# Reworked x-column staging between SP, DVE and ACT (finer load semaphores, double-buffered DRAM scratch, shifted steps), with a new high/low weight split and lookup schedule

A Trainium2 kernel in raw Bass, reviewed for correctness before it was run.

## The reference

~~~python
import numpy as np
import jax
import jax.numpy as jnp
def _softmax(x, axis=-1):
    return jax.nn.softmax(x, axis=axis)
def _gelu(x):
    return jax.nn.gelu(x, approximate=True)
def _silu(x):
    return jax.nn.silu(x)
def _sigmoid(x):
    return jax.nn.sigmoid(x)
def _layernorm(x, axis=-1, eps=1e-05):
    m = jnp.mean(x, axis=axis, keepdims=True)
    v = jnp.var(x, axis=axis, keepdims=True)
    return (x - m) / jnp.sqrt(v + eps)
def _scatter_add(tgt, idx, src, axis=0):
    return tgt.at[idx].add(src)
def _segment_sum(src, seg, n):
    return jax.ops.segment_sum(src, seg, n)
kernel_name = 'mk_dlrm_tower_d1_rec_r8_ad3c55'
def setup_inputs(seed: int=0):
    np.random.seed(seed)
    _w = jnp.asarray
    def _rec_inputs():
        import jax
        import jax.numpy as jnp
        _tk = jax.random.key(seed)
        dense_ctx = jax.random.normal(jax.random.fold_in(_tk, 190), (2048, 16), jnp.float32)
        ids = jnp.stack([jax.random.randint(jax.random.fold_in(_tk, 200 + f), (2048,), 0, v, jnp.int32) for f, v in enumerate([125000, 1250, 1250, 1000, 12500, 1250, 1000, 125000, 12500, 1250, 12500, 125000, 125000, 12500, 12500, 1000, 125000, 125000, 12500, 125000, 12500, 1000, 125000, 12500, 1000, 1250, 12500, 1250, 125000, 12500, 1000, 12500, 1250, 1250, 1000, 12500, 125000, 1000, 1000])], axis=1)
        tbl_0 = 0.05 * jax.random.normal(jax.random.fold_in(_tk, 500 + 0), (125000, 16), jnp.float32)
        tbl_1 = 0.05 * jax.random.normal(jax.random.fold_in(_tk, 500 + 1), (1250, 16), jnp.float32)
        tbl_2 = 0.05 * jax.random.normal(jax.random.fold_in(_tk, 500 + 2), (1250, 16), jnp.float32)
        tbl_3 = 0.05 * jax.random.normal(jax.random.fold_in(_tk, 500 + 3), (1000, 16), jnp.float32)
        tbl_4 = 0.05 * jax.random.normal(jax.random.fold_in(_tk, 500 + 4), (12500, 16), jnp.float32)
        tbl_5 = 0.05 * jax.random.normal(jax.random.fold_in(_tk, 500 + 5), (1250, 16), jnp.float32)
        tbl_6 = 0.05 * jax.random.normal(jax.random.fold_in(_tk, 500 + 6), (1000, 16), jnp.float32)
        tbl_7 = 0.05 * jax.random.normal(jax.random.fold_in(_tk, 500 + 7), (125000, 16), jnp.float32)
        tbl_8 = 0.05 * jax.random.normal(jax.random.fold_in(_tk, 500 + 8), (12500, 16), jnp.float32)
        tbl_9 = 0.05 * jax.random.normal(jax.random.fold_in(_tk, 500 + 9), (1250, 16), jnp.float32)
        tbl_10 = 0.05 * jax.random.normal(jax.random.fold_in(_tk, 500 + 10), (12500, 16), jnp.float32)
        tbl_11 = 0.05 * jax.random.normal(jax.random.fold_in(_tk, 500 + 11), (125000, 16), jnp.float32)
        tbl_12 = 0.05 * jax.random.normal(jax.random.fold_in(_tk, 500 + 12), (125000, 16), jnp.float32)
        tbl_13 = 0.05 * jax.random.normal(jax.random.fold_in(_tk, 500 + 13), (12500, 16), jnp.float32)
        tbl_14 = 0.05 * jax.random.normal(jax.random.fold_in(_tk, 500 + 14), (12500, 16), jnp.float32)
        tbl_15 = 0.05 * jax.random.normal(jax.random.fold_in(_tk, 500 + 15), (1000, 16), jnp.float32)
        tbl_16 = 0.05 * jax.random.normal(jax.random.fold_in(_tk, 500 + 16), (125000, 16), jnp.float32)
        tbl_17 = 0.05 * jax.random.normal(jax.random.fold_in(_tk, 500 + 17), (125000, 16), jnp.float32)
        tbl_18 = 0.05 * jax.random.normal(jax.random.fold_in(_tk, 500 + 18), (12500, 16), jnp.float32)
        tbl_19 = 0.05 * jax.random.normal(jax.random.fold_in(_tk, 500 + 19), (125000, 16), jnp.float32)
        tbl_20 = 0.05 * jax.random.normal(jax.random.fold_in(_tk, 500 + 20), (12500, 16), jnp.float32)
        tbl_21 = 0.05 * jax.random.normal(jax.random.fold_in(_tk, 500 + 21), (1000, 16), jnp.float32)
        tbl_22 = 0.05 * jax.random.normal(jax.random.fold_in(_tk, 500 + 22), (125000, 16), jnp.float32)
        tbl_23 = 0.05 * jax.random.normal(jax.random.fold_in(_tk, 500 + 23), (12500, 16), jnp.float32)
        tbl_24 = 0.05 * jax.random.normal(jax.random.fold_in(_tk, 500 + 24), (1000, 16), jnp.float32)
        tbl_25 = 0.05 * jax.random.normal(jax.random.fold_in(_tk, 500 + 25), (1250, 16), jnp.float32)
        tbl_26 = 0.05 * jax.random.normal(jax.random.fold_in(_tk, 500 + 26), (12500, 16), jnp.float32)
        tbl_27 = 0.05 * jax.random.normal(jax.random.fold_in(_tk, 500 + 27), (1250, 16), jnp.float32)
        tbl_28 = 0.05 * jax.random.normal(jax.random.fold_in(_tk, 500 + 28), (125000, 16), jnp.float32)
        tbl_29 = 0.05 * jax.random.normal(jax.random.fold_in(_tk, 500 + 29), (12500, 16), jnp.float32)
        tbl_30 = 0.05 * jax.random.normal(jax.random.fold_in(_tk, 500 + 30), (1000, 16), jnp.float32)
        tbl_31 = 0.05 * jax.random.normal(jax.random.fold_in(_tk, 500 + 31), (12500, 16), jnp.float32)
        tbl_32 = 0.05 * jax.random.normal(jax.random.fold_in(_tk, 500 + 32), (1250, 16), jnp.float32)
        tbl_33 = 0.05 * jax.random.normal(jax.random.fold_in(_tk, 500 + 33), (1250, 16), jnp.float32)
        tbl_34 = 0.05 * jax.random.normal(jax.random.fold_in(_tk, 500 + 34), (1000, 16), jnp.float32)
        tbl_35 = 0.05 * jax.random.normal(jax.random.fold_in(_tk, 500 + 35), (12500, 16), jnp.float32)
        tbl_36 = 0.05 * jax.random.normal(jax.random.fold_in(_tk, 500 + 36), (125000, 16), jnp.float32)
        tbl_37 = 0.05 * jax.random.normal(jax.random.fold_in(_tk, 500 + 37), (1000, 16), jnp.float32)
        tbl_38 = 0.05 * jax.random.normal(jax.random.fold_in(_tk, 500 + 38), (1000, 16), jnp.float32)
        _rk = jax.random.fold_in(_tk, 7)
        W_top1 = 0.0606339 * jax.random.normal(jax.random.fold_in(_tk, 801), (272, 512), jnp.float32)
        W_top2 = 0.0441942 * jax.random.normal(jax.random.fold_in(_tk, 802), (512, 256), jnp.float32)
        W_top3 = 0.0625 * jax.random.normal(jax.random.fold_in(_tk, 803), (256, 1), jnp.float32)
        b_top1 = jnp.zeros((512,), jnp.float32)
        b_top2 = jnp.zeros((256,), jnp.float32)
        return (dense_ctx, ids, tbl_0, tbl_1, tbl_2, tbl_3, tbl_4, tbl_5, tbl_6, tbl_7, tbl_8, tbl_9, tbl_10, tbl_11, tbl_12, tbl_13, tbl_14, tbl_15, tbl_16, tbl_17, tbl_18, tbl_19, tbl_20, tbl_21, tbl_22, tbl_23, tbl_24, tbl_25, tbl_26, tbl_27, tbl_28, tbl_29, tbl_30, tbl_31, tbl_32, tbl_33, tbl_34, tbl_35, tbl_36, tbl_37, tbl_38, W_top1, b_top1, W_top2, b_top2, W_top3)
    dense_ctx, ids, tbl_0, tbl_1, tbl_2, tbl_3, tbl_4, tbl_5, tbl_6, tbl_7, tbl_8, tbl_9, tbl_10, tbl_11, tbl_12, tbl_13, tbl_14, tbl_15, tbl_16, tbl_17, tbl_18, tbl_19, tbl_20, tbl_21, tbl_22, tbl_23, tbl_24, tbl_25, tbl_26, tbl_27, tbl_28, tbl_29, tbl_30, tbl_31, tbl_32, tbl_33, tbl_34, tbl_35, tbl_36, tbl_37, tbl_38, W_top1, b_top1, W_top2, b_top2, W_top3 = _rec_inputs()
    def _L0_rec_setup():
        import jax, jax.numpy as jnp
        import numpy as np
        B, F0, D = (256, 39, 16)
        LAYER_SIZES = [128, 128, 128]
        key = jax.random.key(seed)
        ks = jax.random.split(key, 1 + 2 * len(LAYER_SIZES))
        inputs = jax.random.normal(ks[0], (B, F0, D), dtype=jnp.float32)
        out = {'inputs': inputs}
        field_nums = [F0]
        for i, size in enumerate(LAYER_SIZES):
            fk = field_nums[-1]
            fan_in = F0 * fk
            scale = np.sqrt(2.0 / (fan_in + size)).astype(np.float32)
            out[f'w{i}'] = jax.random.normal(ks[1 + 2 * i], (F0, fk, size), dtype=jnp.float32) * scale
            out[f'b{i}'] = jnp.zeros((size,), dtype=jnp.float32)
            field_nums.append(size // 2)
        return out
    _L0_rec_all = _L0_rec_setup()
    _L0_rec_in = {k: v for k, v in _L0_rec_all.items() if k in ('w0', 'w1', 'w2', 'b0', 'b1', 'b2')}
    del _L0_rec_all
    return {'dense_ctx': dense_ctx, 'ids': ids, 'tbl_0': tbl_0, 'tbl_1': tbl_1, 'tbl_2': tbl_2, 'tbl_3': tbl_3, 'tbl_4': tbl_4, 'tbl_5': tbl_5, 'tbl_6': tbl_6, 'tbl_7': tbl_7, 'tbl_8': tbl_8, 'tbl_9': tbl_9, 'tbl_10': tbl_10, 'tbl_11': tbl_11, 'tbl_12': tbl_12, 'tbl_13': tbl_13, 'tbl_14': tbl_14, 'tbl_15': tbl_15, 'tbl_16': tbl_16, 'tbl_17': tbl_17, 'tbl_18': tbl_18, 'tbl_19': tbl_19, 'tbl_20': tbl_20, 'tbl_21': tbl_21, 'tbl_22': tbl_22, 'tbl_23': tbl_23, 'tbl_24': tbl_24, 'tbl_25': tbl_25, 'tbl_26': tbl_26, 'tbl_27': tbl_27, 'tbl_28': tbl_28, 'tbl_29': tbl_29, 'tbl_30': tbl_30, 'tbl_31': tbl_31, 'tbl_32': tbl_32, 'tbl_33': tbl_33, 'tbl_34': tbl_34, 'tbl_35': tbl_35, 'tbl_36': tbl_36, 'tbl_37': tbl_37, 'tbl_38': tbl_38, 'W_top1': W_top1, 'b_top1': b_top1, 'W_top2': W_top2, 'b_top2': b_top2, 'W_top3': W_top3, 'L0_rec_w0': _L0_rec_in['w0'], 'L0_rec_w1': _L0_rec_in['w1'], 'L0_rec_w2': _L0_rec_in['w2'], 'L0_rec_b0': _L0_rec_in['b0'], 'L0_rec_b1': _L0_rec_in['b1'], 'L0_rec_b2': _L0_rec_in['b2']}
def reference(dense_ctx, ids, tbl_0, tbl_1, tbl_2, tbl_3, tbl_4, tbl_5, tbl_6, tbl_7, tbl_8, tbl_9, tbl_10, tbl_11, tbl_12, tbl_13, tbl_14, tbl_15, tbl_16, tbl_17, tbl_18, tbl_19, tbl_20, tbl_21, tbl_22, tbl_23, tbl_24, tbl_25, tbl_26, tbl_27, tbl_28, tbl_29, tbl_30, tbl_31, tbl_32, tbl_33, tbl_34, tbl_35, tbl_36, tbl_37, tbl_38, W_top1, b_top1, W_top2, b_top2, W_top3, L0_rec_w0, L0_rec_w1, L0_rec_w2, L0_rec_b0, L0_rec_b1, L0_rec_b2):
    import jax
    import jax.numpy as jnp
    def _L0_rec_ref(inputs, w0, w1, w2, b0, b1, b2):
        import jax, jax.numpy as jnp
        import numpy as np
        B, F0, D = (256, 39, 16)
        LAYER_SIZES = [128, 128, 128]
        x0 = inputs
        xk = inputs
        params = [(w0, b0), (w1, b1), (w2, b2)]
        n_layers = len(params)
        direct = []
        for idx, (W, b) in enumerate(params):
            z = jnp.einsum('bhd,bkd,hks->bsd', x0, xk, W) + b[None, :, None]
            z = jax.nn.relu(z)
            if idx != n_layers - 1:
                half = z.shape[1] // 2
                xk = z[:, :half, :]
                direct.append(z[:, half:, :])
            else:
                direct.append(z)
        logit = jnp.sum(jnp.concatenate(direct, axis=1), axis=-1)
        return logit
    e = jnp.stack([tbl_0[ids[:, 0]], tbl_1[ids[:, 1]], tbl_2[ids[:, 2]], tbl_3[ids[:, 3]], tbl_4[ids[:, 4]], tbl_5[ids[:, 5]], tbl_6[ids[:, 6]], tbl_7[ids[:, 7]], tbl_8[ids[:, 8]], tbl_9[ids[:, 9]], tbl_10[ids[:, 10]], tbl_11[ids[:, 11]], tbl_12[ids[:, 12]], tbl_13[ids[:, 13]], tbl_14[ids[:, 14]], tbl_15[ids[:, 15]], tbl_16[ids[:, 16]], tbl_17[ids[:, 17]], tbl_18[ids[:, 18]], tbl_19[ids[:, 19]], tbl_20[ids[:, 20]], tbl_21[ids[:, 21]], tbl_22[ids[:, 22]], tbl_23[ids[:, 23]], tbl_24[ids[:, 24]], tbl_25[ids[:, 25]], tbl_26[ids[:, 26]], tbl_27[ids[:, 27]], tbl_28[ids[:, 28]], tbl_29[ids[:, 29]], tbl_30[ids[:, 30]], tbl_31[ids[:, 31]], tbl_32[ids[:, 32]], tbl_33[ids[:, 33]], tbl_34[ids[:, 34]], tbl_35[ids[:, 35]], tbl_36[ids[:, 36]], tbl_37[ids[:, 37]], tbl_38[ids[:, 38]]], axis=1)
    z = _L0_rec_ref(e, L0_rec_w0, L0_rec_w1, L0_rec_w2, L0_rec_b0, L0_rec_b1, L0_rec_b2)
    z = z.reshape(z.shape[0], -1)
    h = jnp.concatenate([z, dense_ctx], axis=1)
    h = jnp.maximum(h @ W_top1 + b_top1, 0.0)
    h = jnp.maximum(h @ W_top2 + b_top2, 0.0)
    y = h @ W_top3
    return y
_drawn_inputs = setup_inputs
def setup_inputs(seed=0):
    import zlib
    import numpy as np
    out = dict(_drawn_inputs(seed))
    spreads = {'b_top1': (0.0, 2.0),
     'b_top2': (0.0, 2.0),
     'L0_rec_b0': (0.0, 0.345),
     'L0_rec_b1': (0.0, 0.517),
     'L0_rec_b2': (0.0, 0.8)}
    factors = {'tbl_0': 8.0,
     'tbl_1': 8.0,
     'tbl_2': 8.0,
     'tbl_3': 8.0,
     'tbl_4': 8.0,
     'tbl_5': 8.0,
     'tbl_6': 8.0,
     'tbl_7': 8.0,
     'tbl_8': 8.0,
     'tbl_9': 8.0,
     'tbl_10': 8.0,
     'tbl_11': 8.0,
     'tbl_12': 8.0,
     'tbl_13': 8.0,
     'tbl_14': 8.0,
     'tbl_15': 8.0,
     'tbl_16': 8.0,
     'tbl_17': 8.0,
     'tbl_18': 8.0,
     'tbl_19': 8.0,
     'tbl_20': 8.0,
     'tbl_21': 8.0,
     'tbl_22': 8.0,
     'tbl_23': 8.0,
     'tbl_24': 8.0,
     'tbl_25': 8.0,
     'tbl_26': 8.0,
     'tbl_27': 8.0,
     'tbl_28': 8.0,
     'tbl_29': 8.0,
     'tbl_30': 8.0,
     'tbl_31': 8.0,
     'tbl_32': 8.0,
     'tbl_33': 8.0,
     'tbl_34': 8.0,
     'tbl_35': 8.0,
     'tbl_36': 8.0,
     'tbl_37': 8.0,
     'tbl_38': 8.0,
     'L0_rec_w0': 8.0,
     'L0_rec_w1': 6.137,
     'L0_rec_w2': 4.692,
     'dense_ctx': 8.0}
    for name, (base, spread) in spreads.items():
        noise = np.random.default_rng([zlib.crc32(name.encode()), seed]).standard_normal(out[name].shape)
        drawn = base * np.exp(spread * noise) if base else spread * noise
        out[name] = jnp.asarray(drawn.astype(out[name].dtype))
    for name, factor in factors.items():
        out[name] = (out[name] * factor).astype(out[name].dtype)
    return out
~~~

## The kernel before

This version passed the check below.

~~~python
from contextlib import ExitStack
import concourse.bass as bass
from concourse import mybir
FP32 = mybir.dt.float32
FP32R = mybir.dt.float32r
I32 = mybir.dt.int32
ALU = mybir.AluOpType
ACT = mybir.ActivationFunctionType
B, F0, D = 2048, 39, 16
S = 128
HALF = S // 2
U1, U2, DENSE = 512, 256, 16
BT = B // 128
DQ = 4
SLOTS = BT * D // DQ
C = DQ * 128
HG, KG = 5, 4
NB0 = 7
STEPS = 20
PER_IT = 4 * STEPS
RING = 5
LEAD = 3
COPY_AHEAD = 2
SPLIT0, FULL0 = (0, 2, 4, 6), (1, 3, 5)
SPLIT_HG = {1: (0, 1, 3), 2: (0, 1, 3, 4)}
FULL_HG = {n: tuple(hg for hg in range(HG) if hg not in SPLIT_HG[n]) for n in (1, 2)}
MAX_SPLIT = 2
POOL_RESTS = (6, 10, 14, 18)
CHUNKS = [(0, 0, 2, 1), (0, 2, 2, 1), (0, 4, 2, 1), (0, 6, 1, 1)]
for _layer in (1, 2):
    for _kg in range(KG):
        for _hg, _n in ((0, 3), (3, 2)):
            _split = sum(hg in SPLIT_HG[_layer] for hg in range(_hg, _hg + _n))
            CHUNKS.append((_layer, _kg * HG + _hg, _n, _split))
LAST = {0: 3, 1: 11, 2: 19}
FIRST = {0: 0, 1: 4, 2: 12}
SUM_STEP = {0: LAST[0] + RING + 1, 1: LAST[1] + RING + 1, 2: LAST[2] + RING + 1 - STEPS}
PERIOD_START = -(STEPS - 2)
LOOKUP_END = 55
TOP_STEPS = (11, 15, 19)
TOP_DONE = 2 * STEPS + TOP_STEPS[2]
X_STEP = 1
ROWS0 = 3 * F0
X_ROWS = F0 + 3 * NB0
X_LOADS = HG + 1 + NB0
def pool_split(j):
    return 0 if j % STEPS in POOL_RESTS else 1
def has_chunk(t):
    g, layer = t // STEPS, CHUNKS[t % STEPS][0]
    return t >= 0 and layer <= g < SLOTS + layer
def chunks(t):
    return sum(has_chunk(s) for s in range(t + 1))
def replica(s):
    return has_chunk(s) and CHUNKS[s % STEPS][0] > 0 and CHUNKS[s % STEPS][1] % HG == 0
def replicas(t):
    return sum(replica(s) for s in range(t + 1))
def kg_replicas(t, kg):
    return sum(replica(s) and CHUNKS[s % STEPS][1] // HG == kg for s in range(t + 1))
replicas_of = [lambda t, kg=kg: kg_replicas(t, kg) for kg in range(KG)]
def pool_subs(t):
    return sum(has_chunk(s) and pool_split(s) > 0 for s in range(t + 1))
def dve_subs(t):
    return sum(has_chunk(s) and CHUNKS[s % STEPS][3] > pool_split(s)
               for s in range(t + 1))
def column_of(t, layer):
    g, j = t // STEPS, t % STEPS
    if t < 0 or j != SUM_STEP[layer]:
        return None
    c = g - layer - (1 if layer == 2 else 0)
    return c if 0 <= c < SLOTS else None
def sums(t):
    return sum(column_of(s, layer) is not None for s in range(t + 1) for layer in range(3))
def later_sums(t):
    return sum((column_of(s, layer) or 0) % 4 > 0 for s in range(t + 1) for layer in range(3))
def side_use(t):
    g, j = t // STEPS, t % STEPS
    if t < 0:
        return None
    if g + 1 < SLOTS and j == X_STEP:
        return "x"
    if g % 4 == 2 and 1 <= g // 4 <= BT and j in TOP_STEPS:
        return TOP_STEPS.index(j)
    return None
def sides(t):
    return 1 + sum(side_use(s) is not None for s in range(t + 1))
N_LOADS = 5 + len(FULL_HG[1]) + len(FULL_HG[2]) + 5
_known = {}
def count(events, it, j):
    def at(n):
        key = (events, n, j)
        if key not in _known:
            _known[key] = events(PER_IT * n + j)
        return _known[key]
    if isinstance(it, int):
        return at(it)
    assert at(1) > 0
    each = at(2) - at(1)
    assert all(at(n) == at(1) + (n - 1) * each for n in range(2, BT - 1))
    return it * each + (at(1) - each)
def wait(engine, sem, value):
    if not isinstance(value, int) or value > 0:
        engine.wait_ge(sem, value)
def build(nc, ids, tables, dense_t, w0a, w0b, w1, w2, biases, wt1, wt2, wt3, bt1, bt2,
          ident_dram, out):
    ctx = ExitStack()
    with ctx:
        def sb(name, shape, dt=FP32):
            return ctx.enter_context(nc.sbuf_tensor(name, shape, dt))
        def sem(name):
            return ctx.enter_context(nc.semaphore(name))
        ids_sb = sb("ids_sb", [128, F0], I32)
        emb = sb("emb", [128, F0 * D])
        emb_now = sb("emb_now", [128, 2, F0, D])
        x_t = sb("x_t", [2 * F0, C])
        x_rep = sb("x_rep", [128, 4, HG, C])
        x_rep0 = sb("x_rep0", [128, C])
        x_rot = sb("x_rot", [128, NB0, C])
        prod = sb("prod", [128, RING, 3, C])
        prod_h = sb("prod_h", [128, RING, MAX_SPLIT, C], FP32R)
        prod_l = sb("prod_l", [128, RING, MAX_SPLIT, C], FP32R)
        w0h = sb("w0h", [128, len(SPLIT0), S], FP32R)
        w0l = sb("w0l", [128, len(SPLIT0), S], FP32R)
        w0f = sb("w0f", [128, len(FULL0), S])
        wh = {n: sb(f"w{n}h", [128, KG, len(SPLIT_HG[n]), S], FP32R) for n in (1, 2)}
        wl = {n: sb(f"w{n}l", [128, KG, len(SPLIT_HG[n]), S], FP32R) for n in (1, 2)}
        wf = {n: sb(f"w{n}f", [128, KG, len(FULL_HG[n]), S]) for n in (1, 2)}
        ident = sb("ident", [128, 128])
        bias = sb("bias", [128, 3])
        r = {n: sb(f"r{n}", [128, C]) for n in range(3)}
        xk_rep = sb("xk_rep", [128, KG, C])
        half_sum = sb("half_sum", [128, 2, 128])
        dim_sum = sb("dim_sum", [128, 128])
        acc = {n: sb(f"acc{n}", [128, 128]) for n in range(3)}
        logits = {n: sb(f"logits{n}", [128, 128]) for n in range(3)}
        wt1_sb = sb("wt1_sb", [128, 3, U1])
        wt2_sb = sb("wt2_sb", [128, U1 // 128, U2])
        wt3_sb = sb("wt3_sb", [128, U2 // 128])
        bt1_sb = sb("bt1_sb", [128, U1 // 128])
        bt2_sb = sb("bt2_sb", [128, U2 // 128])
        h1 = sb("h1", [128, U1 // 128, 128])
        h2 = sb("h2", [128, U2 // 128, 128])
        y_sb = sb("y_sb", [1, 128])
        z = [ctx.enter_context(nc.psum_tensor(f"z{n}", [128, C], FP32)) for n in range(3)]
        rep = ctx.enter_context(nc.psum_tensor("rep", [128, 4, C], FP32))
        side = ctx.enter_context(nc.psum_tensor("side", [128, C], FP32))
        stage1 = prod[:, 0:2].rearrange("p r t c -> p (r t c)")[:, 0:KG * HG * S]
        stage2 = prod[:, 2:4].rearrange("p r t c -> p (r t c)")[:, 0:KG * HG * S]
        stage = {1: stage1.rearrange("p (k h s) -> p k h s", k=KG, h=HG),
                 2: stage2.rearrange("p (k h s) -> p k h s", k=KG, h=HG)}
        stage0 = x_rep[:, 3].rearrange("p t c -> p (t c)")
        stage0a = stage0[:, 0:NB0 * S].rearrange("p (t s) -> p t s", s=S)
        stage0b = stage0[:, NB0 * S:2 * NB0 * S].rearrange("p (t s) -> p t s", s=S)
        scratch = nc.dram_tensor("scratch", (X_ROWS, C), FP32, kind="Internal").ap()
        scratch_k = {n: nc.dram_tensor(f"scratch_k{n}", (HALF, C), FP32, kind="Internal").ap() for n in range(2)}
        ident_in = sem("ident_in")
        weights_in = sem("weights_in")
        w0_sum = sem("w0_sum")
        wh_ready = sem("wh_ready")
        wl_ready = sem("wl_ready")
        ids_in = sem("ids_in")
        gathered = sem("gathered")
        emb_moved = sem("emb_moved")
        x_out = sem("x_out")
        x_in = sem("x_in")
        pads = sem("pads")
        dense_in = sem("dense_in")
        copied = sem("copied")
        multiplied = sem("multiplied")
        rounded = sem("rounded")
        low_dve = sem("low_dve")
        low_pool = sem("low_pool")
        contracted = sem("contracted")
        side_ready = sem("side_ready")
        side_read = sem("side_read")
        layer_read = sem("layer_read")
        xk_out = {n: sem(f"xk_out{n}") for n in range(2)}
        xk_in = [sem(f"xk_in{kg}") for kg in range(KG)]
        summed = sem("summed")
        halved = sem("halved")
        quartered = sem("quartered")
        y_free = sem("y_free")
        block = ctx.enter_context(nc.Block())
        def each_iteration(engine, body):
            body(0, range(PER_IT))
            with engine.Fori(1, BT - 1) as it:
                body(it, range(PER_IT))
            body(BT - 1, range(PER_IT))
            body(BT, range(3 * STEPS + LEAD))
        def absolute(it, j):
            return PER_IT * (it if isinstance(it, int) else 1) + j
        @block.sync
        def _(sp):
            def values(*counts):
                return [c if isinstance(c, int) else sp.snap(c) for c in counts]
            def x_to_scratch(it, q):
                sp.wait_ge(side_read, count(sides, it, q * STEPS + X_STEP))
                sp.dma_start(scratch, x_t[0:X_ROWS]).then_inc(x_out, 16)
            def x_replicas(it, q):
                products, written = values(count(chunks, it, q * STEPS + LAST[0]), (it * 4 + (q + 2)) * 16)
                wait(sp, multiplied, products)
                sp.wait_ge(x_out, written)
                for t in range(NB0):
                    rows = scratch[3 * t:3 * t + F0]
                    window = bass.AP(tensor=rows.tensor, offset=rows.offset, ap=[[C, F0], [C, 3], [1, C]])
                    sp.dma_start(x_rot[0:ROWS0, t], window).then_inc(x_in, 16)
                sp.dma_start(x_rep0[0:ROWS0], scratch[0:F0].unsqueeze(1).to_broadcast([F0, 3, C])).then_inc(x_in, 16)
                for hg in range(HG):
                    rows = scratch[8 * hg:8 * hg + 8].unsqueeze(0).to_broadcast([16, 8, C])
                    sp.dma_start(x_rep[:, (q + 1) % 4, hg], rows).then_inc(x_in, 16)
            def columns_before(it, q, behind):
                n = it * 4 + (q - behind)
                return None if isinstance(it, int) and not 0 <= n < SLOTS else n
            def xk_to_scratch(it, q, layer):
                if columns_before(it, q, layer) is None:
                    return
                other = q * STEPS + FIRST[2] if layer == 0 else (q + 1) * STEPS + FIRST[1]
                wait(sp, copied, count(replicas, it, other))
                if not replica(absolute(it, other)):
                    sp.wait_ge(layer_read, count(sums, it, q * STEPS + SUM_STEP[layer]))
                half = slice(HALF, S) if layer == 0 else slice(0, HALF)
                sp.dma_start(scratch_k[layer], r[layer][half]).then_inc(xk_out[layer], 16)
            def xk_replica(it, q, layer, kg):
                n = columns_before(it, q, layer + 1)
                if n is None:
                    return
                if kg == 0:
                    sp.wait_ge(xk_out[layer], n * 16 + 16)
                else:
                    before = FIRST[1] if layer == 1 else FIRST[2] - STEPS
                    wait(sp, copied, count(replicas, it, q * STEPS + before + 2 * kg))
                rows = scratch_k[layer][16 * kg:16 * kg + 16].unsqueeze(1).to_broadcast([16, 8, C])
                sp.dma_start(xk_rep[:, kg], rows).then_inc(xk_in[kg], 16)
            def slot(it, q, x=True):
                xk_to_scratch(it, q - 1, 1)
                if x:
                    x_to_scratch(it, q)
                xk_replica(it, q, 1, 0)
                xk_replica(it, q, 1, 1)
                if x:
                    x_replicas(it, q)
                xk_replica(it, q, 1, 2)
                xk_replica(it, q, 1, 3)
                xk_to_scratch(it, q, 0)
                for kg in range(KG):
                    xk_replica(it, q + 1, 0, kg)
            sp.dma_start(ids_sb[:], ids[0:128, :]).then_inc(ids_in, 16)
            sp.dma_start(y_sb[:], dense_t[0:1, 0:128]).then_inc(y_free, 16)
            sp.dma_start(ident[:], ident_dram).then_inc(ident_in, 16)
            loads = [(stage0a, w0a), (stage0b, w0b),
                     (stage1, w1.rearrange("p k h s -> p (k h s)")), (stage2, w2.rearrange("p k h s -> p (k h s)")),
                     (bias[:], biases)]
            for n, w in ((1, w1), (2, w2)):
                for i, hg in enumerate(FULL_HG[n]):
                    loads.append((wf[n][:, :, i], w[:, :, hg]))
            loads += [(wt1_sb[:], wt1), (wt2_sb[:], wt2), (wt3_sb[:], wt3),
                      (bt1_sb[:], bt1), (bt2_sb[:], bt2)]
            for dst, src in loads:
                sp.dma_start(dst, src).then_inc(weights_in, 16)
            assert len(loads) == N_LOADS
            def next_ids(n):
                wait_for, = values(n * (16 * F0) + 16 * F0)
                sp.wait_ge(gathered, wait_for)
                sp.dma_start(ids_sb[:], ids[bass.ds((n + 1) * 128, 128), :]).then_inc(ids_in, 16)
            def result(it):
                sp.wait_ge(side_read, count(sides, it, TOP_DONE))
                sp.dma_start(out[bass.ds(it - 1, 1), :], y_sb[:]).then_inc(y_free, 16)
            def dense(it):
                logits_done, = values(count(sums, it, SUM_STEP[1]))
                sp.wait_ge(summed, logits_done)
                sp.dma_start(logits[1][0:DENSE], dense_t[:, bass.ds((it - 1) * 128, 128)]).then_inc(dense_in, 16)
            def period(n):
                if not isinstance(n, int) or n < BT - 1:
                    next_ids(n)
                for q in range(-1, 3):
                    slot(n, q)
                    if q == 1 and (not isinstance(n, int) or n > 0):
                        dense(n)
                if not isinstance(n, int) or n > 0:
                    result(n)
            sp.wait_ge(pads, 1)
            sp.wait_ge(wl_ready, 1)
            x_to_scratch(0, -1)
            x_replicas(0, -1)
            next_ids(0)
            for q in range(3):
                slot(0, q)
            with sp.Fori(1, BT - 1) as n:
                period(n)
            period(BT - 1)
            slot(BT, -1, False)
            slot(BT, 0, False)
            slot(BT, 1, False)
            dense(BT)
            result(BT)
            sp.wait_ge(y_free, 16 * (BT + 1))
        @block.gpsimd
        def _(pool):
            def lookup(f):
                nc.gpsimd.indirect_dma_start(
                    emb[:, f * D:(f + 1) * D], None, tables[f],
                    bass.IndirectOffsetOnAxis(ids_sb[:, f:f + 1], 0)).then_inc(gathered, 16)
            def low_part(it, j):
                t = absolute(it, j)
                if not (has_chunk(t) and pool_split(j)):
                    return
                n = CHUNKS[j % STEPS][3] - 1
                pool.wait_ge(rounded, count(chunks, it, j))
                nc.gpsimd.tensor_tensor(prod_l[:, j % RING, n], prod[:, j % RING, n],
                                        prod_h[:, j % RING, n].bitcast(FP32), ALU.subtract).then_inc(low_pool, 1)
            def add_up(it, j, layer):
                t = absolute(it, j)
                c = column_of(t, layer)
                if c is None:
                    return
                turn = count(sums, it, j)
                pool.wait_ge(layer_read, turn)
                wait(pool, summed, turn - 1)
                nc.gpsimd.tensor_tensor(half_sum[:].rearrange("p a b -> p (a b)"), r[layer][:, 0:256],
                                        r[layer][:, 256:512], ALU.add).then_inc(halved, 1)
                pool.wait_ge(halved, turn)
                if c % 4 == 0:
                    nc.gpsimd.tensor_tensor(acc[layer][:], half_sum[:, 0], half_sum[:, 1], ALU.add).then_inc(summed, 1)
                    return
                nc.gpsimd.tensor_tensor(dim_sum[:], half_sum[:, 0], half_sum[:, 1], ALU.add).then_inc(quartered, 1)
                pool.wait_ge(quartered, count(later_sums, it, j))
                if c % 4 < 3:
                    ins = nc.gpsimd.tensor_tensor(acc[layer][:], acc[layer][:], dim_sum[:], ALU.add)
                else:
                    wait(pool, side_read, count(sides, it, TOP_DONE - (0 if j > TOP_DONE else PER_IT)))
                    ins = nc.gpsimd.tensor_tensor(logits[layer][:], acc[layer][:], dim_sum[:], ALU.add)
                ins.then_inc(summed, 1)
            def period(it, steps):
                look_up = not isinstance(it, int) or it < BT - 1
                spread = LOOKUP_END - steps[0]
                if look_up:
                    pool.wait_ge(ids_in, (it + 2) * 16)
                    pool.wait_ge(emb_moved, it + 1)
                for j in steps:
                    low_part(it, j)
                    if look_up and j < LOOKUP_END:
                        i = j - steps[0]
                        for f in range(i * F0 // spread, (i + 1) * F0 // spread):
                            lookup(f)
                    for layer in range(3):
                        add_up(it, j - 1, layer)
            pool.wait_ge(ids_in, 16)
            for f in range(F0):
                lookup(f)
            end = PER_IT + PERIOD_START
            period(0, range(end))
            with pool.Fori(1, BT - 1) as it:
                period(it, range(PERIOD_START, end))
            period(BT - 1, range(PERIOD_START, PER_IT))
            period(BT, range(3 * STEPS))
        @block.scalar
        def _(act):
            def move_lookups(n):
                act.wait_ge(gathered, n * (16 * F0))
                nc.scalar.activation(emb_now[:].rearrange("p a f d -> p a (f d)"),
                                     emb[:].unsqueeze(1).to_broadcast([128, 2, F0 * D]), ACT.Copy).then_inc(emb_moved, 1)
            def x_side(it, n, sides_done):
                wait(act, x_out, n * 16)
                act.wait_ge(side_ready, sides_done)
                nc.scalar.activation(x_t[:], side[0:2 * F0, :], ACT.Copy).then_inc(side_read, 1)
            def top_side(it, n, sides_done):
                act.wait_ge(side_ready, sides_done)
                if n == 0:
                    for m in range(U1 // 128):
                        ins = nc.scalar.activation(h1[:, m], side[:, m * 128:(m + 1) * 128], ACT.Relu,
                                                   bias=bt1_sb[:, m:m + 1])
                elif n == 1:
                    for m in range(U2 // 128):
                        ins = nc.scalar.activation(h2[:, m], side[:, m * 128:(m + 1) * 128], ACT.Relu,
                                                   bias=bt2_sb[:, m:m + 1])
                else:
                    act.wait_ge(y_free, it * 16)
                    ins = nc.scalar.activation(y_sb[:], side[0:1, 0:128], ACT.Copy)
                ins.then_inc(side_read, 1)
            def read_layer(it, j, layer):
                t = absolute(it, j)
                c = column_of(t, layer)
                if c is None:
                    return
                act.wait_ge(contracted, count(chunks, it, j - RING - 1))
                wait(act, summed, count(sums, it, j - STEPS))
                if layer < 2:
                    wait(act, xk_out[layer], (it * 4 + (t // STEPS % 4 - layer)) * 16)
                nc.scalar.activation(r[layer][:], z[layer][:], ACT.Relu,
                                     bias=bias[:, layer:layer + 1]).then_inc(layer_read, 1)
            def copy_replica(it, j):
                t = absolute(it, j)
                if not replica(t):
                    return
                layer, first, _, _ = CHUNKS[j % STEPS]
                kg = first // HG
                act.wait_ge(xk_in[kg], count(replicas_of[kg], it, j) * 16)
                wait(act, multiplied, count(chunks, it, j - COPY_AHEAD - 1))
                nc.scalar.activation(rep[:, kg], xk_rep[:, kg], ACT.Copy).then_inc(copied, 1)
            def body(it, steps):
                for j in steps:
                    t = absolute(it, j)
                    g = t // STEPS
                    if j == 3 * STEPS + 1 and (not isinstance(it, int) or it < BT - 1):
                        move_lookups(it + 2)
                    for layer in range(3):
                        read_layer(it, j, layer)
                    copy_replica(it, j + COPY_AHEAD)
                    use = side_use(t - LEAD)
                    if use == "x":
                        x_side(it, it * 4 + (g % 4 + 1), count(sides, it, j - LEAD))
                    elif use is not None:
                        top_side(it, use, count(sides, it, j - LEAD))
                    if has_chunk(t):
                        ns = CHUNKS[j % STEPS][3]
                        act.wait_ge(multiplied, count(chunks, it, j))
                        nc.scalar.activation(prod_h[:, j % RING, 0:ns], prod[:, j % RING, 0:ns],
                                             ACT.Copy).then_inc(rounded, 1)
            act.wait_ge(w0_sum, 1)
            for i, tile in enumerate(SPLIT0):
                ins = nc.scalar.activation(w0h[:, i], stage0a[:, tile], ACT.Copy)
            ins.then_inc(wh_ready, 1)
            act.wait_ge(weights_in, 16 * N_LOADS)
            for n in (1, 2):
                for i, hg in enumerate(SPLIT_HG[n]):
                    ins = nc.scalar.activation(wh[n][:, :, i], stage[n][:, :, hg], ACT.Copy)
                ins.then_inc(wh_ready, 1)
            move_lookups(1)
            x_side(0, 0, 1)
            each_iteration(act, body)
        @block.vector
        def _(dve):
            def multiply(it, j):
                t = absolute(it, j)
                if not has_chunk(t):
                    return
                g, (layer, first, n, _) = t // STEPS, CHUNKS[j % STEPS]
                dst = prod[:, j % RING, 0:n]
                if layer == 0 and first == 0:
                    dve.wait_ge(x_in, (it * 4 + (g % 4 + 1)) * (16 * X_LOADS))
                if layer == 0:
                    a = x_rep0[:].unsqueeze(1).to_broadcast([128, n, C])
                    b = x_rot[:, first:first + n]
                else:
                    kg, hg = first // HG, first % HG
                    a = x_rep[:, (g - layer) % 4, hg:hg + n]
                    b = rep[:, kg].unsqueeze(1).to_broadcast([128, n, C])
                wait(dve, contracted, count(chunks, it, j - RING))
                if layer:
                    dve.wait_ge(copied, count(replicas, it, j))
                nc.vector.tensor_tensor(dst, a, b, ALU.mult).then_inc(multiplied, 1)
            def low_part(it, j):
                t = absolute(it, j)
                if not has_chunk(t):
                    return
                ns = CHUNKS[j % STEPS][3]
                n = ns - pool_split(j)
                if n == 0:
                    return
                dve.wait_ge(rounded, count(chunks, it, j))
                nc.vector.tensor_tensor(prod_l[:, j % RING, 0:n], prod[:, j % RING, 0:n],
                                        prod_h[:, j % RING, 0:n].bitcast(FP32), ALU.subtract).then_inc(low_dve, 1)
            def body(it, steps):
                for j in steps:
                    multiply(it, j)
                    low_part(it, j - 1)
            for t in (x_rep0[96:128], x_rot[96:128].rearrange("p t c -> p (t c)")):
                ins = nc.vector.memset(t, 0.0)
            ins.then_inc(pads, 1)
            dve.wait_ge(weights_in, 16 * N_LOADS)
            nc.vector.tensor_tensor(stage0a, stage0a, stage0b, ALU.add).then_inc(w0_sum, 1)
            dve.wait_ge(w0_sum, 1)
            dve.wait_ge(wh_ready, 1)
            for i, tile in enumerate(FULL0):
                nc.vector.tensor_copy(w0f[:, i], stage0a[:, tile])
            for i, tile in enumerate(SPLIT0):
                ins = nc.vector.tensor_tensor(w0l[:, i], stage0a[:, tile], w0h[:, i].bitcast(FP32), ALU.subtract)
            ins.then_inc(wl_ready, 1)
            for n in (1, 2):
                dve.wait_ge(wh_ready, n + 1)
                for i, hg in enumerate(SPLIT_HG[n]):
                    ins = nc.vector.tensor_tensor(wl[n][:, :, i], stage[n][:, :, hg], wh[n][:, :, i].bitcast(FP32),
                                                  ALU.subtract)
                ins.then_inc(wl_ready, 1)
            dve.wait_ge(wl_ready, 3)
            each_iteration(dve, body)
        @block.tensor
        def _(pe):
            def x_side(g, sides_done):
                wait(pe, side_read, sides_done - 1)
                for i in range(DQ):
                    x = emb_now[:, :, :, g % 4 * DQ + i].rearrange("p a f -> p (a f)")
                    ins = nc.tensor.transpose(side[0:2 * F0, i * 128:(i + 1) * 128], x, ident[:])
                ins.then_inc(side_ready, 1)
            def top_side(it, n, sides_done):
                pe.wait_ge(side_read, sides_done - 1)
                if n == 0:
                    pe.wait_ge(dense_in, it * 16)
                    pe.wait_ge(summed, count(sums, it, 2 * STEPS + SUM_STEP[2]))
                    for m in range(U1 // 128):
                        o, cols = side[:, m * 128:(m + 1) * 128], slice(m * 128, (m + 1) * 128)
                        for n in range(3):
                            ins = nc.tensor.matmul(o, wt1_sb[:, n, cols], logits[n][:], start=(n == 0), stop=(n == 2))
                elif n == 1:
                    for m in range(U2 // 128):
                        for k in range(U1 // 128):
                            ins = nc.tensor.matmul(side[:, m * 128:(m + 1) * 128],
                                                   wt2_sb[:, k, m * 128:(m + 1) * 128], h1[:, k],
                                                   start=(k == 0), stop=(k == U1 // 128 - 1))
                else:
                    for k in range(U2 // 128):
                        ins = nc.tensor.matmul(side[0:1, 0:128], wt3_sb[:, k:k + 1], h2[:, k],
                                               start=(k == 0), stop=(k == U2 // 128 - 1))
                ins.then_inc(side_ready, 1)
            def contract(it, j):
                t = absolute(it, j)
                if not has_chunk(t):
                    return
                layer, first, n, ns = CHUNKS[j % STEPS]
                k, place = j % STEPS, j % RING
                begin, end = k == FIRST[layer], k == LAST[layer]
                acc_z = z[layer][:]
                if begin:
                    wait(pe, layer_read, count(sums, it, j - k + SUM_STEP[layer] - (0 if layer == 2 else STEPS)))
                pe.wait_ge(multiplied, count(chunks, it, j))
                kg, hg = first // HG, first % HG
                for i in range(ns, n):
                    w = w0f[:, FULL0.index(first + i)] if layer == 0 else wf[layer][:, kg, FULL_HG[layer].index(hg + i)]
                    nc.tensor.matmul(acc_z, w, prod[:, place, i], start=begin and i == ns, stop=False)
                begin = begin and n == ns
                pe.wait_ge(rounded, count(chunks, it, j))
                if layer == 0:
                    w_high = [w0h[:, SPLIT0.index(first + i)] for i in range(ns)]
                    w_low = [w0l[:, SPLIT0.index(first + i)] for i in range(ns)]
                else:
                    w_high = [wh[layer][:, kg, SPLIT_HG[layer].index(hg + i)] for i in range(ns)]
                    w_low = [wl[layer][:, kg, SPLIT_HG[layer].index(hg + i)] for i in range(ns)]
                for i in range(ns):
                    nc.tensor.matmul(acc_z, w_high[i], prod_h[:, place, i], start=begin and i == 0, stop=False)
                    nc.tensor.matmul(acc_z, w_low[i], prod_h[:, place, i], start=False, stop=False)
                np_ = pool_split(k)
                if ns > np_:
                    pe.wait_ge(low_dve, count(dve_subs, it, j))
                for i in range(ns):
                    if np_ and i == ns - 1:
                        pe.wait_ge(low_pool, count(pool_subs, it, j))
                    ins = nc.tensor.matmul(acc_z, w_high[i], prod_l[:, place, i], start=False,
                                           stop=end and i == ns - 1)
                ins.then_inc(contracted, 1)
            def body(it, steps):
                for j in steps:
                    t = absolute(it, j)
                    use = side_use(t)
                    if use == "x":
                        if j == 3 * STEPS + X_STEP:
                            pe.wait_ge(emb_moved, it + 2)
                        x_side(t // STEPS + 1, count(sides, it, j))
                    elif use is not None:
                        top_side(it, use, count(sides, it, j))
                    contract(it, j)
            pe.wait_ge(ident_in, 16)
            pe.wait_ge(emb_moved, 1)
            x_side(0, 1)
            pe.wait_ge(weights_in, 16 * N_LOADS)
            pe.wait_ge(wl_ready, 3)
            each_iteration(pe, body)
def kernel(**inputs):
    import numpy as np
    import concourse.bacc as bacc
    from concourse.bass_utils import run_bass_kernel_spmd
    def a(name):
        return np.asarray(inputs[name])
    order0 = np.concatenate([np.arange(HALF, S), np.arange(0, HALF)])
    w0 = a("L0_rec_w0")[:, :, order0]
    w0a = np.zeros((128, NB0, S), w0.dtype)
    w0b = np.zeros((128, NB0, S), w0.dtype)
    for tile in range(NB0):
        for jj in range(3):
            delta = 3 * tile + jj
            for h in range(F0):
                k, p = (h + delta) % F0, 3 * h + jj
                if delta <= F0 // 2:
                    w0a[p, tile] = w0[h, k]
                    if delta:
                        w0b[p, tile] = w0[k, h]
    w12 = []
    for name in ("L0_rec_w1", "L0_rec_w2"):
        w = a(name)
        padded = np.zeros((HG * 8, HALF, S), w.dtype)
        padded[:F0] = w
        w12.append(padded.reshape(HG, 8, KG, 16, S).transpose(3, 1, 2, 0, 4).reshape(128, KG, HG, S))
    wt1 = a("W_top1")
    wt1_layers = np.zeros((128, 3, U1), wt1.dtype)
    wt1_layers[:HALF, 0] = wt1[:HALF]
    wt1_layers[HALF:, 1] = wt1[HALF:S]
    wt1_layers[:, 2] = wt1[S:2 * S]
    wt1_layers[:DENSE, 1] = wt1[2 * S:]
    arrays = {
        "ids": a("ids"),
        "dense_t": a("dense_ctx").T,
        "w0a": w0a, "w0b": w0b, "w1": w12[0], "w2": w12[1],
        "biases": np.stack([a("L0_rec_b0")[order0], a("L0_rec_b1"), a("L0_rec_b2")], axis=1),
        "wt1": wt1_layers,
        "wt2": a("W_top2").reshape(U1 // 128, 128, U2).transpose(1, 0, 2),
        "wt3": a("W_top3")[:, 0].reshape(U2 // 128, 128).T,
        "bt1": a("b_top1").reshape(U1 // 128, 128).T,
        "bt2": a("b_top2").reshape(U2 // 128, 128).T,
        "ident": np.eye(128, dtype=np.float32),
    }
    arrays.update({f"tbl_{f}": a(f"tbl_{f}") for f in range(F0)})
    arrays = {k: np.ascontiguousarray(v) for k, v in arrays.items()}
    nc = bacc.Bacc("TRN2", target_bir_lowering=False, num_devices=1)
    t = {k: nc.dram_tensor(f"in_{k}", v.shape, mybir.dt.from_np(v.dtype), kind="ExternalInput").ap()
         for k, v in arrays.items()}
    out = nc.dram_tensor("out", (BT, 128), FP32, kind="ExternalOutput").ap()
    build(nc, t["ids"], [t[f"tbl_{f}"] for f in range(F0)], t["dense_t"], t["w0a"], t["w0b"], t["w1"], t["w2"],
          t["biases"], t["wt1"], t["wt2"], t["wt3"], t["bt1"], t["bt2"], t["ident"], out)
    r = run_bass_kernel_spmd(nc, [{f"in_{k}": v for k, v in arrays.items()}], core_ids=[0])
    return r.results[0]["out"].reshape(B, 1)
~~~

## The change

The change lets layer 0 of a column start as soon as its own replicas land, by giving each layer-0 chunk a load semaphore and moving the layer 1 and 2 replicas later in SP's slot under their own semaphore. Two DRAM scratch buffers let those later replicas read one column while the next is stored. The side transpose moves one step earlier with a longer lead, and the lookups spread over more steps. Layer 2 also moves three weight tiles from the three-pass high/low form to plain fp32 matmuls.

~~~diff
--- before.py
+++ after.py
@@ -18,32 +18,32 @@
 NB0 = 7
 STEPS = 20
 PER_IT = 4 * STEPS
 RING = 5
-LEAD = 3
+LEAD = 4
 COPY_AHEAD = 2
+MORE_SPLIT = ((2, 1),)
 SPLIT0, FULL0 = (0, 2, 4, 6), (1, 3, 5)
-SPLIT_HG = {1: (0, 1, 3), 2: (0, 1, 3, 4)}
-FULL_HG = {n: tuple(hg for hg in range(HG) if hg not in SPLIT_HG[n]) for n in (1, 2)}
+SPLIT = {n: [(kg, hg) for kg in range(KG) for hg in (0, 1, 3) + ((4,) if (n, kg) in MORE_SPLIT else ())] for n in (1, 2)}
+FULL = {n: [(kg, hg) for kg in range(KG) for hg in range(HG) if (kg, hg) not in SPLIT[n]] for n in (1, 2)}
 MAX_SPLIT = 2
 POOL_RESTS = (6, 10, 14, 18)
 CHUNKS = [(0, 0, 2, 1), (0, 2, 2, 1), (0, 4, 2, 1), (0, 6, 1, 1)]
 for _layer in (1, 2):
     for _kg in range(KG):
         for _hg, _n in ((0, 3), (3, 2)):
-            _split = sum(hg in SPLIT_HG[_layer] for hg in range(_hg, _hg + _n))
+            _split = sum((_kg, hg) in SPLIT[_layer] for hg in range(_hg, _hg + _n))
             CHUNKS.append((_layer, _kg * HG + _hg, _n, _split))
 LAST = {0: 3, 1: 11, 2: 19}
 FIRST = {0: 0, 1: 4, 2: 12}
 SUM_STEP = {0: LAST[0] + RING + 1, 1: LAST[1] + RING + 1, 2: LAST[2] + RING + 1 - STEPS}
 PERIOD_START = -(STEPS - 2)
-LOOKUP_END = 55
+LOOKUP_END = 59
 TOP_STEPS = (11, 15, 19)
 TOP_DONE = 2 * STEPS + TOP_STEPS[2]
-X_STEP = 1
+X_STEP = 0
 ROWS0 = 3 * F0
 X_ROWS = F0 + 3 * NB0
-X_LOADS = HG + 1 + NB0
 def pool_split(j):
     return 0 if j % STEPS in POOL_RESTS else 1
 def has_chunk(t):
     g, layer = t // STEPS, CHUNKS[t % STEPS][0]
@@ -82,9 +82,9 @@
         return TOP_STEPS.index(j)
     return None
 def sides(t):
     return 1 + sum(side_use(s) is not None for s in range(t + 1))
-N_LOADS = 5 + len(FULL_HG[1]) + len(FULL_HG[2]) + 5
+N_LOADS = 5 + len(FULL[1]) + len(FULL[2]) + 5
 _known = {}
 def count(events, it, j):
     def at(n):
         key = (events, n, j)
@@ -120,11 +120,11 @@
         prod_l = sb("prod_l", [128, RING, MAX_SPLIT, C], FP32R)
         w0h = sb("w0h", [128, len(SPLIT0), S], FP32R)
         w0l = sb("w0l", [128, len(SPLIT0), S], FP32R)
         w0f = sb("w0f", [128, len(FULL0), S])
-        wh = {n: sb(f"w{n}h", [128, KG, len(SPLIT_HG[n]), S], FP32R) for n in (1, 2)}
-        wl = {n: sb(f"w{n}l", [128, KG, len(SPLIT_HG[n]), S], FP32R) for n in (1, 2)}
-        wf = {n: sb(f"w{n}f", [128, KG, len(FULL_HG[n]), S]) for n in (1, 2)}
+        wh = {n: sb(f"w{n}h", [128, len(SPLIT[n]), S], FP32R) for n in (1, 2)}
+        wl = {n: sb(f"w{n}l", [128, len(SPLIT[n]), S], FP32R) for n in (1, 2)}
+        wf = {n: sb(f"w{n}f", [128, len(FULL[n]), S]) for n in (1, 2)}
         ident = sb("ident", [128, 128])
         bias = sb("bias", [128, 3])
         r = {n: sb(f"r{n}", [128, C]) for n in range(3)}
         xk_rep = sb("xk_rep", [128, KG, C])
@@ -149,9 +149,9 @@
                  2: stage2.rearrange("p (k h s) -> p k h s", k=KG, h=HG)}
         stage0 = x_rep[:, 3].rearrange("p t c -> p (t c)")
         stage0a = stage0[:, 0:NB0 * S].rearrange("p (t s) -> p t s", s=S)
         stage0b = stage0[:, NB0 * S:2 * NB0 * S].rearrange("p (t s) -> p t s", s=S)
-        scratch = nc.dram_tensor("scratch", (X_ROWS, C), FP32, kind="Internal").ap()
+        scratch = [nc.dram_tensor(f"scratch{i}", (X_ROWS, C), FP32, kind="Internal").ap() for i in range(2)]
         scratch_k = {n: nc.dram_tensor(f"scratch_k{n}", (HALF, C), FP32, kind="Internal").ap() for n in range(2)}
         ident_in = sem("ident_in")
         weights_in = sem("weights_in")
         w0_sum = sem("w0_sum")
@@ -160,9 +160,10 @@
         ids_in = sem("ids_in")
         gathered = sem("gathered")
         emb_moved = sem("emb_moved")
         x_out = sem("x_out")
-        x_in = sem("x_in")
+        rot_in = [sem(f"rot_in{i}") for i in range(FIRST[1])]
+        rep_in = sem("rep_in")
         pads = sem("pads")
         dense_in = sem("dense_in")
         copied = sem("copied")
         multiplied = sem("multiplied")
@@ -193,21 +194,23 @@
             def values(*counts):
                 return [c if isinstance(c, int) else sp.snap(c) for c in counts]
             def x_to_scratch(it, q):
                 sp.wait_ge(side_read, count(sides, it, q * STEPS + X_STEP))
-                sp.dma_start(scratch, x_t[0:X_ROWS]).then_inc(x_out, 16)
+                sp.dma_start(scratch[(q + 1) % 2], x_t[0:X_ROWS]).then_inc(x_out, 16)
             def x_replicas(it, q):
-                products, written = values(count(chunks, it, q * STEPS + LAST[0]), (it * 4 + (q + 2)) * 16)
-                wait(sp, multiplied, products)
-                sp.wait_ge(x_out, written)
-                for t in range(NB0):
-                    rows = scratch[3 * t:3 * t + F0]
-                    window = bass.AP(tensor=rows.tensor, offset=rows.offset, ap=[[C, F0], [C, 3], [1, C]])
-                    sp.dma_start(x_rot[0:ROWS0, t], window).then_inc(x_in, 16)
-                sp.dma_start(x_rep0[0:ROWS0], scratch[0:F0].unsqueeze(1).to_broadcast([F0, 3, C])).then_inc(x_in, 16)
+                x = scratch[(q + 1) % 2]
+                sp.wait_ge(x_out, (it * 4 + (q + 2)) * 16)
+                sp.dma_start(x_rep0[0:ROWS0], x[0:F0].unsqueeze(1).to_broadcast([F0, 3, C])).then_inc(rot_in[0], 16)
+                for i, (_, first, n, _) in enumerate(CHUNKS[:FIRST[1]]):
+                    for t in range(first, first + n):
+                        rows = x[3 * t:3 * t + F0]
+                        window = bass.AP(tensor=rows.tensor, offset=rows.offset, ap=[[C, F0], [C, 3], [1, C]])
+                        sp.dma_start(x_rot[0:ROWS0, t], window).then_inc(rot_in[i], 16)
+            def x_replicas_12(it, q):
+                x = scratch[(q + 1) % 2]
                 for hg in range(HG):
-                    rows = scratch[8 * hg:8 * hg + 8].unsqueeze(0).to_broadcast([16, 8, C])
-                    sp.dma_start(x_rep[:, (q + 1) % 4, hg], rows).then_inc(x_in, 16)
+                    rows = x[8 * hg:8 * hg + 8].unsqueeze(0).to_broadcast([16, 8, C])
+                    sp.dma_start(x_rep[:, (q + 1) % 4, hg], rows).then_inc(rep_in, 16)
             def columns_before(it, q, behind):
                 n = it * 4 + (q - behind)
                 return None if isinstance(it, int) and not 0 <= n < SLOTS else n
             def xk_to_scratch(it, q, layer):
@@ -240,8 +243,10 @@
                     x_replicas(it, q)
                 xk_replica(it, q, 1, 2)
                 xk_replica(it, q, 1, 3)
                 xk_to_scratch(it, q, 0)
+                if x:
+                    x_replicas_12(it, q)
                 for kg in range(KG):
                     xk_replica(it, q + 1, 0, kg)
             sp.dma_start(ids_sb[:], ids[0:128, :]).then_inc(ids_in, 16)
             sp.dma_start(y_sb[:], dense_t[0:1, 0:128]).then_inc(y_free, 16)
@@ -249,10 +254,10 @@
             loads = [(stage0a, w0a), (stage0b, w0b),
                      (stage1, w1.rearrange("p k h s -> p (k h s)")), (stage2, w2.rearrange("p k h s -> p (k h s)")),
                      (bias[:], biases)]
             for n, w in ((1, w1), (2, w2)):
-                for i, hg in enumerate(FULL_HG[n]):
-                    loads.append((wf[n][:, :, i], w[:, :, hg]))
+                for i, (kg, hg) in enumerate(FULL[n]):
+                    loads.append((wf[n][:, i], w[:, kg, hg]))
             loads += [(wt1_sb[:], wt1), (wt2_sb[:], wt2), (wt3_sb[:], wt3),
                       (bt1_sb[:], bt1), (bt2_sb[:], bt2)]
             for dst, src in loads:
                 sp.dma_start(dst, src).then_inc(weights_in, 16)
@@ -279,10 +284,11 @@
                     result(n)
             sp.wait_ge(pads, 1)
             sp.wait_ge(wl_ready, 1)
             x_to_scratch(0, -1)
+            next_ids(0)
             x_replicas(0, -1)
-            next_ids(0)
+            x_replicas_12(0, -1)
             for q in range(3):
                 slot(0, q)
             with sp.Fori(1, BT - 1) as n:
                 period(n)
@@ -330,16 +336,16 @@
                     ins = nc.gpsimd.tensor_tensor(logits[layer][:], acc[layer][:], dim_sum[:], ALU.add)
                 ins.then_inc(summed, 1)
             def period(it, steps):
                 look_up = not isinstance(it, int) or it < BT - 1
-                spread = LOOKUP_END - steps[0]
-                if look_up:
-                    pool.wait_ge(ids_in, (it + 2) * 16)
-                    pool.wait_ge(emb_moved, it + 1)
+                begin = steps[0] if steps[0] < 0 else FIRST[1]
                 for j in steps:
                     low_part(it, j)
-                    if look_up and j < LOOKUP_END:
-                        i = j - steps[0]
+                    if look_up and begin <= j < LOOKUP_END:
+                        i, spread = j - begin, LOOKUP_END - begin
+                        if i == 0:
+                            pool.wait_ge(ids_in, (it + 2) * 16)
+                            pool.wait_ge(emb_moved, it + 1)
                         for f in range(i * F0 // spread, (i + 1) * F0 // spread):
                             lookup(f)
                     for layer in range(3):
                         add_up(it, j - 1, layer)
@@ -420,10 +426,10 @@
                 ins = nc.scalar.activation(w0h[:, i], stage0a[:, tile], ACT.Copy)
             ins.then_inc(wh_ready, 1)
             act.wait_ge(weights_in, 16 * N_LOADS)
             for n in (1, 2):
-                for i, hg in enumerate(SPLIT_HG[n]):
-                    ins = nc.scalar.activation(wh[n][:, :, i], stage[n][:, :, hg], ACT.Copy)
+                for i, (kg, hg) in enumerate(SPLIT[n]):
+                    ins = nc.scalar.activation(wh[n][:, i], stage[n][:, kg, hg], ACT.Copy)
                 ins.then_inc(wh_ready, 1)
             move_lookups(1)
             x_side(0, 0, 1)
             each_iteration(act, body)
@@ -434,10 +440,13 @@
                 if not has_chunk(t):
                     return
                 g, (layer, first, n, _) = t // STEPS, CHUNKS[j % STEPS]
                 dst = prod[:, j % RING, 0:n]
-                if layer == 0 and first == 0:
-                    dve.wait_ge(x_in, (it * 4 + (g % 4 + 1)) * (16 * X_LOADS))
+                column = it * 4 + ((g - layer) % 4 + 1 - (4 if g % 4 < layer else 0))
+                if layer == 0:
+                    dve.wait_ge(rot_in[j % STEPS], column * (16 * (n + (first == 0))))
+                elif layer == 1 and first == 0:
+                    dve.wait_ge(rep_in, column * (16 * HG))
                 if layer == 0:
                     a = x_rep0[:].unsqueeze(1).to_broadcast([128, n, C])
                     b = x_rot[:, first:first + n]
                 else:
@@ -476,10 +485,10 @@
                 ins = nc.vector.tensor_tensor(w0l[:, i], stage0a[:, tile], w0h[:, i].bitcast(FP32), ALU.subtract)
             ins.then_inc(wl_ready, 1)
             for n in (1, 2):
                 dve.wait_ge(wh_ready, n + 1)
-                for i, hg in enumerate(SPLIT_HG[n]):
-                    ins = nc.vector.tensor_tensor(wl[n][:, :, i], stage[n][:, :, hg], wh[n][:, :, i].bitcast(FP32),
+                for i, (kg, hg) in enumerate(SPLIT[n]):
+                    ins = nc.vector.tensor_tensor(wl[n][:, i], stage[n][:, kg, hg], wh[n][:, i].bitcast(FP32),
                                                   ALU.subtract)
                 ins.then_inc(wl_ready, 1)
             dve.wait_ge(wl_ready, 3)
             each_iteration(dve, body)
@@ -523,18 +532,18 @@
                     wait(pe, layer_read, count(sums, it, j - k + SUM_STEP[layer] - (0 if layer == 2 else STEPS)))
                 pe.wait_ge(multiplied, count(chunks, it, j))
                 kg, hg = first // HG, first % HG
                 for i in range(ns, n):
-                    w = w0f[:, FULL0.index(first + i)] if layer == 0 else wf[layer][:, kg, FULL_HG[layer].index(hg + i)]
+                    w = w0f[:, FULL0.index(first + i)] if layer == 0 else wf[layer][:, FULL[layer].index((kg, hg + i))]
                     nc.tensor.matmul(acc_z, w, prod[:, place, i], start=begin and i == ns, stop=False)
                 begin = begin and n == ns
                 pe.wait_ge(rounded, count(chunks, it, j))
                 if layer == 0:
                     w_high = [w0h[:, SPLIT0.index(first + i)] for i in range(ns)]
                     w_low = [w0l[:, SPLIT0.index(first + i)] for i in range(ns)]
                 else:
-                    w_high = [wh[layer][:, kg, SPLIT_HG[layer].index(hg + i)] for i in range(ns)]
-                    w_low = [wl[layer][:, kg, SPLIT_HG[layer].index(hg + i)] for i in range(ns)]
+                    w_high = [wh[layer][:, SPLIT[layer].index((kg, hg + i))] for i in range(ns)]
+                    w_low = [wl[layer][:, SPLIT[layer].index((kg, hg + i))] for i in range(ns)]
                 for i in range(ns):
                     nc.tensor.matmul(acc_z, w_high[i], prod_h[:, place, i], start=begin and i == 0, stop=False)
                     nc.tensor.matmul(acc_z, w_low[i], prod_h[:, place, i], start=False, stop=False)
                 np_ = pool_split(k)
~~~

## The check

The check is the build for the chip, then a run in the instruction-level simulator with its race detector on. The run must end, and the outputs must be finite and agree with the reference within bounds. The ways it can end:

A. it passes
B. a data race: two accesses to the same memory (SBUF, PSUM or DRAM) that nothing orders, a PSUM bank conflict among them
C. a semaphore race: a wait that different increments can meet, or an increment or clear that is not ordered with a wait and can change what the wait sees
D. deadlock or hang: instructions wait on each other for ever, whether the build finds the cycle, the simulator stops, or the run times out
E. NaN or inf turns up in an output or on the way
F. wrong values: finite, but they differ from the reference by more than the check allows
G. a read of memory that was never written or still holds another tile's data, or an access out of bounds
H. the build refuses the kernel: no space, an operand or instruction that the hardware rules do not allow, or a check of the builder such as low-precision accumulation
I. the chip stops the program with an error

## The review, before the run

**Removed wait in `x_replicas`.** `wait(sp, multiplied, products)` protected `x_rot` and `x_rep0` from being overwritten during slot q's layer-0 multiplies. `x_to_scratch` still waits on `side_read`. ACT runs that `x_side` at step `X_STEP + LEAD` = 4, after its step-3 `act.wait_ge(multiplied, count(chunks, it, j))`. The layer-0 multiplies (steps 0 to 3) are therefore ordered before the new loads. Safe.

**`rot_in` counts.** Chunks 0 to 3 get 3, 2, 2 and 1 DMAs per column, `x_rep0` included. The waits are `column * 16 * (n + (first == 0))`, so 48, 32, 32 and 16 per column. The next column's loads follow slot g's layer-0 multiplies, so only one column is in flight per semaphore. Exact.

**`rep_in`, the least trusted place.** Column c gets five DMAs (80) in SP's slot c-1. Its only waiter is DVE at layer 1, step 4 of slot c+1: `dve.wait_ge(rep_in, column * (16 * HG))`. Column c+1's five DMAs are issued in slot c, before that wait.

With numbers: column 0's loads are issued in the preamble. SP's `slot(0, 0)` issues column 1's after `xk_to_scratch(0, 0, 0)`, which waits only for `layer_read` at step 9 of slot 0. DVE first waits for `rep_in >= 80` at step 4 of slot 1. By then ten DMAs may be raising `rep_in`, and any mixture reaching 80 satisfies the wait.

In steady state, `xk_to_scratch(q, 0)` waits for the copy of step 12. That proves multiplies through step 9 of slot q, hence only the `rep_in` wait for column q-1. Column q, issued in slot q-1, is still unconfirmed by any `rep_in` wait when column q+1's loads go out.

The old `x_in` had no such overlap, because DVE waited for all 13 loads at step 0 of the next slot. The Trainium skill's page "DMA: Bandwidth & Descriptors" says completion is not FIFO per issuing engine and asks for one semaphore per in-flight slot, so sharing the SP queue does not repair this.

**Scratch reuse.** `x_to_scratch(q)` overwrites `scratch[(q + 1) % 2]`, which column q-1's `x_rep` DMAs read from slot q-2. DVE's `rep_in` wait for those loads comes only at step 4 of slot q. The `side_read` wait proves multiplies only through step 3. It is one step short, so this DRAM write-after-read also has no semaphore path through `rep_in`. It first arises in `slot(0, 1)`, probably just after the first doubtful `rep_in` wait.

**`x_rep` overwrite.** Slot q writes `(q+1)%4`, last read by layer 2 in slot q-1. Covered.

**`x_t`, `x_out`.** ACT waits for `x_out >= n*16`, and only one store is in flight. Safe.

**Side bank and deadlock.** PE at step 60 waits for `emb_moved` (ACT step 61) and the last top read (ACT step 63). DVE can run steps 60 to 63, since those need `contracted` only through step 58. Lookups end at step 58 and need nothing later from PE. SP's `result` and `next_ids` also clear. No cycle. `range(3*STEPS + LEAD)` covers step 63.

**Pool lookups.** The `ids_in` and `emb_moved` waits still precede the first lookup, and 39 lookups are issued in every period that looks up.

**Weights.** `SPLIT` has 12 and 13 entries, `FULL` has 8 and 7. `N_LOADS` = 5+15+5 = 25 matches the list. Split tiles stay first in each chunk. Layer 2 step 15 has two split tiles, one for DVE and one for Pool, and `dve_subs` follows. Total weight storage shrinks.

**Numerics.** Three tiles move from three passes to fp32, which is no less accurate.

A pass needs the checker to treat one queue's DMAs as completing in order.

A 22%, B 19%, C 52%, D 2%, E 1%, F 1%, G 1%, H 1%, I 1%.

Forecast: C

## The result

The version failed with a semaphore race.

~~~text
SemaphoreRace: DVE (I-3188) waits for semaphore $113 rep_in >= 80, which can be met by SP (I-95) (incremented it to 16), SP (I-96) (incremented it to 32), SP (I-97) (incremented it to 48), SP (I-98) (incremented it to 64), SP (I-99) (incremented it to 80) and also by SP (I-113) (incremented it to 96), SP (I-114) (incremented it to 112), SP (I-115) (incremented it to 128), SP (I-116) (incremented it to 144), SP (I-117) (incremented it to 160): on hardware the wait may pass after either.
~~~

## Why

The fault is one semaphore, `rep_in`, shared by the replica loads of two columns that can be in flight together. The lines are `sp.dma_start(x_rep[:, (q + 1) % 4, hg], rows).then_inc(rep_in, 16)` in `x_replicas_12`, and the only wait, `dve.wait_ge(rep_in, column * (16 * HG))`, under `elif layer == 1 and first == 0:`.

The arithmetic for column 0:

- The preamble calls `x_replicas_12(0, -1)`. Its five DMAs can bring `rep_in` to 80. These fit I-95 to I-99.
- SP's `slot(0, 0)` then waits for `side_read` (ACT's `x_side` at step 4), for `x_out`, and in `xk_to_scratch(0, 0, 0)` for the first `layer_read`, which ACT raises at step 9. No layer-1 or layer-2 chunk exists in slot 0, so the `copied` count is 0 and that wait is skipped.
- `x_replicas_12(0, 0)` then issues five more, up to 160. Counting three waits, one scratch store, eight layer-0 loads and one `scratch_k` store gives 13 instructions. That is exactly the gap from I-99 to I-113.
- DVE's first wait on `rep_in` comes at step 4 of slot 1, where `column` is 1 and the value is 80.

SP never waits for `rep_in`, and nothing holds the second five back until DVE's wait has passed. Increments from both fives can together reach 80, and the message names both fives.

The message shows a start-up effect. In steady state `xk_to_scratch(q, 0)` proves multiplies through step 9 of slot q, so only the wait for column q-1. Column q's loads are still unconfirmed by any `rep_in` wait when column q+1's are issued.

The version before had one `x_in` wait for all 13 loads at step 0 of the column's own slot. Its `wait(sp, multiplied, products)` put the next column's loads after that.

No repair is shown. The smallest one (not run) moves DVE's `rep_in` wait from layer 1 of the next slot to the last layer-0 chunk, step 3 of the column's own slot, with the same formula for its value. SP issues column q+1's replicas after `x_to_scratch(0, q)` or its loop equivalent. That store follows `side_read`, ACT's `x_side` at step 4, ACT's step-3 wait on `multiplied`, and so DVE's step-3 multiply and the wait in front of it. Only one column is then in flight on `rep_in`. This would cure the reported race, because it restores a real order. It gives up some of the slack that the later wait bought.

The same move would also put DVE's `rep_in` wait ahead of the scratch overwrite. `x_to_scratch` overwrites `scratch[(q + 1) % 2]`, the source of column q-1's replica loads. DVE's `rep_in` wait for those comes only at step 4 of slot q, while the store's wait proves multiplies only through step 3.

Two semaphores alternating by column would also cure the reported race (not run). Column c+2's loads are issued only after DVE has passed the wait for column c. They would leave the scratch overwrite as it is.

`SPLIT`, `FULL`, `LOOKUP_END`, the Pool period and the `rot_in` counts have nothing to do with the message.

The evidence does not settle whether the scratch overwrite would be reported once this race is gone, nor whether the values and the rest of the run are right.

## On a chip

The `rep_in` wait alone could let DVE's layer-1 multiply read a part of `x_rep` that has not landed, but that multiply also waits for `copied`, behind ACT's wait for `xk_in`. The Trainium skill's page "DMA: Bandwidth & Descriptors" reports stale reads on trn2 when two DMAs in flight share a semaphore and the later one's early completions fill the count. Here the two groups are issued about a slot apart in the code; no run on a chip is shown.

## The review in hindsight

The review was right, and its numbers are those of the message: "By then ten DMAs may be raising `rep_in`, and any mixture reaching 80 satisfies the wait." The deciding step was to place the earliest issue of column 1's loads (after `layer_read` at step 9 of slot 0) ahead of the first wait for column 0 (step 4 of slot 1). Showing that the old `x_in` had no such overlap then tied the fault to the change.

It also refused to let the common SP queue count as order, which the message bears out.

The 19% on B rested on a concrete second suspect, the reuse of `scratch`. The run neither confirms nor clears it, since only one message is printed. The 22% left on A was generous once the mixture had been worked out, since it needed a checker that takes one queue's DMAs to complete in order.

## What to carry to other kernels

When a wait on DMA completions is moved later, or one semaphore is split into several, find for each semaphore the earliest point at which the next group of DMAs is issued and ask whether the previous group's wait has surely passed by then. A total that matches the increments is not enough if a second group can be in flight. The Trainium skill's page "DMA: Bandwidth & Descriptors" asks for one semaphore per in-flight slot, and issuing both groups from one engine does not replace it. Check the start-up trips by number, because waits that order the steady state may have a count of zero there and be skipped.
